# A change to a kernel

A Trainium2 kernel in raw Bass. Each change is traced through the code before it is run; then its result is given, and at the end why.

## The inputs

The reference program's inputs, by name, type and shape:

~~~text
x: float32 [128, 64, 128]
adj: int32 [128, 64, 64]
L0_gnn_W: float32 [128, 128]
L0_gnn_a: float32 [1, 256]
L0_ffn_Wq_pk: float32 [128, 1024]
L0_ffn_pk_keys: float32 [2, 128, 8, 64]
L0_ffn_Wq: float32 [128, 1024]
L0_ffn_keys_table: float32 [131072, 128]
L0_ffn_values_table: float32 [131072, 128]
L0_ffn_Wo: float32 [1024, 128]
L1_gnn_W_msg: float32 [128, 128]
L1_gnn_W_upd: float32 [128, 128]
L1_gnn_bias: float32 [128]
L1_ffn_attention_mask: float32 [8, 1, 1, 2048]
L1_ffn_wr: float32 [128, 1]
L1_ffn_br: float32 [1]
L1_ffn_w1: float32 [128, 512]
L1_ffn_b1: float32 [512]
L1_ffn_w2: float32 [512, 128]
L1_ffn_b2: float32 [128]
~~~

## The kernel

This version passes the check below. Parts that the changes do not touch are left out, as marked.

~~~python
from contextlib import ExitStack
import numpy as np
import concourse.bass as bass
from concourse import mybir
ALU = mybir.AluOpType
ACT = mybir.ActivationFunctionType
AX = mybir.AxisListType
F32 = mybir.dt.float32
U32 = mybir.dt.uint32
U8 = mybir.dt.uint8
I32 = mybir.dt.int32
P = 128
G = 64
D = 128
H = 8
TOPK = 16
NKEY = 128
DK = 64
HID = 512
HC = HID // P
KEPT = 31
SLOTS = 4
ROW_GROUPS = ((0, 5), (5, 11), (11, TOPK))
NG = len(ROW_GROUPS)
SIDE_HEAD = H - 1
SIDE = 5
SIDE_GROUPS = ((SIDE, 9), (9, 13), (13, TOPK))
ROW_BYTES = 2 * D * 4
SP_FETCHES = ([(j, q, q + 32) for j in (0, 1) for q in range(0, P, 32)]
              + [(4, 0, 32), (4, 32, 64), (4, 64, 96), (4, 96, 112)])
ACT_FETCHES = ([(j, q, q + 16) for j in (2, 3) for q in (0, 16)]
               + [(j, q, q + 12) for j in (2, 3) for q in range(32, P, 12)] + [(4, 112, P)])
SP_ROWS = sum(q1 - q0 for _, q0, q1 in SP_FETCHES)
ACT_ROWS = sum(q1 - q0 for _, q0, q1 in ACT_FETCHES)
assert SP_ROWS + ACT_ROWS == SIDE * P
TURNS = H * NG
HALF = HC // 2
QUAD = 4
EPS = 1e-5
NEG_EDGE = -1.0e9
NEG_CAUSAL = -1.0e30
NEG_TAKEN = -3.0e38
GELU_C = 1.5957691216057308
GELU_A = 0.044715
BLOCKS = ((0, 1, 0, 8), (1, 1, 0, 4), (2, 2, 0, 2), (4, 4, 0, 1),
          (0, 1, 8, 8), (1, 1, 4, 4), (2, 2, 2, 3), (4, 4, 1, 2), (8, 8, 0, 1))
CAND = sum(ni * nj for _, ni, _, nj in BLOCKS)
NEAR = sum(ni * nj for _, ni, _, nj in BLOCKS[:4])
PLACE = 2.0 ** 15
class Tile:
    def __init__(self, i, p):
        self.i, self.p, self.n = i, p, i * 2 + p
    def next(self):
        return Tile(self.i, 1) if self.p == 0 else Tile(self.i + 1, 0)
    def prev(self):
        return Tile(self.i, 0) if self.p == 1 else Tile(self.i - 1, 1)
class Steps:
    def __init__(self, eng, sem):
        self.eng, self.sem, self.count = eng, sem, 0
    def mark(self, ins):
        self.count += 1
        ins.then_inc(self.sem, 1)
    def settle(self):
        self.eng.wait_ge(self.sem, self.count)
    def then(self, ins):
        self.mark(ins)
        self.settle()
    def restart(self):
        self.settle()
        self.eng.sem_clear(self.sem)
        self.count = 0
def pool_groups(h):
    return SIDE_GROUPS if h == SIDE_HEAD else ROW_GROUPS
def build(nc, x, adj, gat_wT, gat_a, wq_pk, keysT, wq, table, wo, w_msg, w_upd, bias, wr, br, w1, b1, w2, b2, out):
    TILES = x.shape[0] // P
    ctx = ExitStack()
    with ctx:
        def sb(name, shape, dt=F32):
            return ctx.enter_context(nc.sbuf_tensor(name, shape, dt))
        def bank(name):
            return ctx.enter_context(nc.psum_tensor(name, [P, 4, P], F32))
        def sem(name):
            return ctx.enter_context(nc.semaphore(name))
        def sems(name, n):
            return [sem(f"{name}{i}") for i in range(n)]
        ident = sb("ident", [P, P])
        ident_g = sb("ident_g", [P, G])
        before_g = sb("before_g", [P, G])
        before = sb("before", [P, P])
        causal = sb("causal", [P, P])
        neg_edge = sb("neg_edge", [P, G])
        place_i = sb("place_i", [P, CAND], I32)
        place = sb("place", [P, CAND])
        head_i = sb("head_i", [P, H], I32)
        head_row = sb("head_row", [P, H])
        gat_w_sb = sb("gat_w_sb", [P, D])
        a_cols = sb("a_cols", [P, 2])
        a_left = sb("a_left", [P, P])
        a_right = sb("a_right", [P, P])
        wq_pk_sb = sb("wq_pk_sb", [P, 2 * H * DK])
        keys_sb = sb("keys_sb", [P, H, 2, NKEY])
        wq_sb = sb("wq_sb", [P, H * D])
        wo_sb = sb("wo_sb", [P, H, D])
        w_msg_sb = sb("w_msg_sb", [P, D])
        w_upd_sb = sb("w_upd_sb", [P, D])
        bias_sb = sb("bias_sb", [P, D])
        wr_col = sb("wr_col", [P, 1])
        wr_sb = sb("wr_sb", [P, P])
        br_sb = sb("br_sb", [P, 1])
        w1_sb = sb("w1_sb", [P, HID])
        b1_sb = sb("b1_sb", [P, HC])
        w2_sb = sb("w2_sb", [P, HC, D])
        b2_sb = sb("b2_sb", [P, D])
        x_in = sb("x_in", [P, 2, D])
        adj_in = sb("adj_in", [P, 2, G], I32)
        adj_f = sb("adj_f", [P, 2, P])
        x1 = sb("x1", [P, 2, D])
        qT = sb("qT", [P, 2, H, P])
        row_idx = sb("row_idx", [P, 2, H, TOPK], U32)
        row_w = sb("row_w", [P, 2, H, TOPK])
        out_sb = sb("out_sb", [P, 2, D])
        ln_stats = sb("ln_stats", [P, 4, 6])
        ln_mv = sb("ln_mv", [P, 4, 2])
        ln_ve = sb("ln_ve", [P, 4])
        ln_log = sb("ln_log", [P, 4])
        ln_r0 = sb("ln_r0", [P, 4])
        ln_c = sb("ln_c", [P, 4])
        ln_r = sb("ln_r", [P, 4])
        xn = sb("xn", [P, 4, D])
        xnT = sb("xnT", [P, 4, P])
        gh_sb = sb("gh_sb", [P, D])
        ghT_sb = sb("ghT_sb", [P, P])
        no_edge = sb("no_edge", [P, G], I32)
        edge_raw = sb("edge_raw", [P, G])
        edge = sb("edge", [P, G])
        gat_negmax = sb("gat_negmax", [P, 1])
        gat_sum = sb("gat_sum", [P, 1])
        gat_rsum = sb("gat_rsum", [P, 1])
        gat_p = sb("gat_p", [P, P])
        gat_pT_sb = sb("gat_pT_sb", [P, P])
        qpT = sb("qpT", [P, H, P])
        best = sb("best", [P, 2 * QUAD, 2, TOPK])
        best_u = sb("best_u", [P, QUAD, 2, TOPK], U32)
        left = sb("left", [P, 4, NKEY])
        pair_left = sb("pair_left", [P, QUAD, CAND])
        top_s = sb("top_s", [P, QUAD, TOPK])
        top_u = sb("top_u", [P, QUAD, TOPK], U32)
        top_place = sb("top_place", [P, QUAD, TOPK])
        apart = sb("apart", [P, QUAD, TOPK // 2, CAND])
        row_f = sb("row_f", [P, QUAD, TOPK])
        top_d = sb("top_d", [P, QUAD, TOPK])
        top_e = sb("top_e", [P, QUAD, TOPK])
        top_sum = sb("top_sum", [P, QUAD])
        top_rsum = sb("top_rsum", [P, QUAD])
        rows = sb("rows", [P, SLOTS, TOPK, 2 * D])
        side = sb("side", [P, 2, SIDE, 2 * D])
        side_f = sb("side_f", [P, SIDE])
        side_at = sb("side_at", [SIDE, 2, P], U32)
        table_bytes = table.bitcast(U8).flatten()
        diag = sb("diag", [P, 2, TOPK, P])
        kT_sb = sb("kT_sb", [P, 2, P])
        kv_sb = sb("kv_sb", [P, 4, 2 * D])
        at_sm = sb("at_sm", [P, 2, P])
        at_negmax = sb("at_negmax", [P, 2])
        at_sum = sb("at_sum", [P, 2])
        at_rsum = sb("at_rsum", [P, 2])
        at_p = sb("at_p", [P, 2, P])
        at_pn = sb("at_pn", [P, 2, P])
        at_pT_sb = sb("at_pT_sb", [P, 2, P])
        at_oT_sb = sb("at_oT_sb", [P, H, P])
        x2 = sb("x2", [P, D])
        x3 = sb("x3", [P, D])
        mh_sb = sb("mh_sb", [P, D + 1])
        deg_c = sb("deg_c", [P, 3])
        upd_b = sb("upd_b", [P, D])
        node_sum = sb("node_sum", [P, D])
        wts = sb("wts", [P, G])
        wts_tmp = sb("wts_tmp", [P, G])
        own_w = sb("own_w", [P, 1])
        rank_gt = sb("rank_gt", [P, 1])
        rank_eq = sb("rank_eq", [P, 1])
        rank = sb("rank", [P, 1])
        scale_w = sb("scale_w", [P, 1])
        hid = sb("hid", [P, HC, P])
        hid_q = sb("hid_q", [P, HC, P])
        hid_a = sb("hid_a", [P, HC, P])
        hid_e = sb("hid_e", [P, HC, P])
        hid_g = sb("hid_g", [P, HC, P])
        y_sb = sb("y_sb", [P, D])
        ps_kv = [bank(f"ps_kv{i}") for i in range(2)]
        ps_sim = [bank(f"ps_sim{i}") for i in range(2)]
        ps_at = bank("ps_at")
        ps_c = bank("ps_c")
        ps_hid = bank("ps_hid")
        ps_pair = ctx.enter_context(nc.psum_tensor("ps_pair", [P, 2 * QUAD, G], F32))
        gat_consts_loaded = sem("gat_consts_loaded")
        consts_loaded = sem("consts_loaded")
        consts_made = sem("consts_made")
        consts_spread = sem("consts_spread")
        x_loaded = sems("x_loaded", 2)
        adj_loaded = sems("adj_loaded", 2)
        inputs_used = sem("inputs_used")
        stored = sems("stored", 2)
        var_ready = sems("var_ready", 4)
        rstd_ready = sems("rstd_ready", 4)
        xn_ready = sems("xn_ready", 4)
        xnT_psum = sems("xnT_psum", 4)
        xnT_ready = sems("xnT_ready", 4)
        gat_h = sem("gat_h")
        gat_h_sb = sem("gat_h_sb")
        gat_e = sem("gat_e")
        gat_e_sb = sem("gat_e_sb")
        gat_max = sem("gat_max")
        gat_exp = sem("gat_exp")
        gat_pT = sem("gat_pT")
        gat_pT_done = sem("gat_pT_done")
        gat_o = sem("gat_o")
        q_psum = sem("q_psum")
        q_copied = sem("q_copied")
        sim_ready = sem("sim_ready")
        sim_used = sem("sim_used")
        top_ready = sem("top_ready")
        top_exp = sem("top_exp")
        choice_ready = sem("choice_ready")
        rows_landed = [sems(f"rows_landed{h}_", NG) for h in range(H)]
        side_cols = sem("side_cols")
        side_psum = sem("side_psum")
        side_ready = sem("side_ready")
        sp_landed = sems("sp_landed", 2)
        act_landed = sems("act_landed", 2)
        side_done = sem("side_done")
        side_go = sem("side_go")
        pool_go = sem("pool_go")
        diag_ready = sem("diag_ready")
        kv_done = sem("kv_done")
        kv_copied = sem("kv_copied")
        at_kT = sem("at_kT")
        at_kT_done = sem("at_kT_done")
        at_s = sem("at_s")
        at_max = sem("at_max")
        at_exp = sem("at_exp")
        at_norm = sem("at_norm")
        at_pT = sem("at_pT")
        at_pT_done = sem("at_pT_done")
        at_oT = sem("at_oT")
        at_oT_done = sem("at_oT_done")
        mem_out = sem("mem_out")
        msg_h = sem("msg_h")
        msg_h_sb = sem("msg_h_sb")
        msg_sum = sem("msg_sum")
        ffn_in = sem("ffn_in")
        hid_ready = sem("hid_ready")
        hid_square = sem("hid_square")
        gelu_arg = sem("gelu_arg")
        gelu_exp = sem("gelu_exp")
        gelu_ready = sem("gelu_ready")
        ffn_out = sem("ffn_out")
        out_ready = sem("out_ready")
        vec_steps = sem("vec_steps")
        vec_go = sem("vec_go")
        act_steps = sem("act_steps")
        GAT_CONSTS = [(a_cols[:, :], gat_a), (gat_w_sb[:, :], gat_wT)]
        CONSTS = [
            (wq_pk_sb[:, :], wq_pk), (keys_sb[0:DK, :, 0, :], keysT[0:DK]), (keys_sb[DK:P, :, 1, :], keysT[DK:P]),
            (wq_sb[:, :], wq), (wo_sb[:, :, :], wo.rearrange("(h d) n -> d h n", d=D)),
            (w_msg_sb[:, :], w_msg), (w_upd_sb[:, :], w_upd), (bias_sb[:, :], bias.partition_broadcast(P)),
            (wr_col[:, :], wr), (br_sb[:, :], br.partition_broadcast(P)), (w1_sb[:, :], w1),
            (b1_sb[:, :], b1), (w2_sb[:, :, :], w2.rearrange("(c p) n -> p c n", p=P)),
            (b2_sb[:, :], b2.partition_broadcast(P)),
        ]
        MEMSETS = 10
        POOL_CONSTS = MEMSETS + 3
        SPREAD = 10
        T_NORM0, T_PROJECT, T_EDGES, T_SOFTMAX, T_MIX, T_NORM1, T_QUERIES = 1, 2, 3, 4, 5, 6, 7
        T_WO, T_NORM2, T_MESSAGES, T_SUMS, T_NORM3, T_HIDDEN, T_OUT = 4, 9, 10, 11, 12, 13, 15
        T_SIMS = (8, 9, 11, 13)
        T_MORE_QUERIES = (20, 21)
        T_KEYS = (8, 10, 12, 14)
        T_PAIRS = (12, 16)
        T_SIDE = 20
        T_FETCHES = tuple(range(21))
        def pair_at(prev, t, turn):
            k = turn // 6 - 1
            return (t, k, turn % 6) if k >= 0 else (prev, H // 2 - 1, turn % 6)
        block = ctx.enter_context(nc.Block())
        def addresses(kind, t, j, q0, q1):
            _, picks = nc.values_load_multi_w_load_instructions(
                side_at[j:j + 1, t.p, q0:q1], engines=(kind,), min_val=0, max_val=(H * NKEY * NKEY - 1) * ROW_BYTES,
                skip_runtime_bounds_check_because="it is made of two keys' numbers and a head's")
            return picks
        def fetch(queue, t, j, q, at):
            return queue.dma_start(side[q:q + 1, t.p, j, :].bitcast(U8), table_bytes[bass.ds(at, ROW_BYTES)].unsqueeze(0))
        @block.sync
        def _(sp):
            def load(t):
                sp.dma_start(x_in[:, t.p, :], x[bass.ds(t.n * P, P), :]).then_inc(x_loaded[t.p], 16)
                sp.dma_start(adj_in[:, t.p, :], adj[bass.ds(t.n * P, P), :]).then_inc(adj_loaded[t.p], 16)
            def side_rows(t):
                sp.wait_ge(side_ready, t.n + 1)
                sp.wait_ge(side_done, t.n + 1)
                sp.sem_inc(side_go, 1)
                for j, q0, q1 in SP_FETCHES:
                    picks = addresses(mybir.EngineType.SP, t, j, q0, q1)
                    for q in range(q0, q1):
                        fetch(sp, t, j, q, picks[q - q0]).then_inc(sp_landed[t.p], 16)
            def load_after(t):
                sp.wait_ge(inputs_used, t.n + 1)
                load(Tile(t.i + 1, t.p))
            def store(t):
                sp.wait_ge(out_ready, t.n + 1)
                sp.dma_start(out[bass.ds(t.n * P, P), :], out_sb[:, t.p, :]).then_inc(stored[t.p], 16)
# ... lines 312 to 374 left out
        def _(dve):
            own = Steps(dve, vec_steps)
            mark, then, settle = own.mark, own.then, own.settle
            V = nc.vector
            def norm_stats(t, j, src):
                then(V.bn_stats(ln_stats[:, j, :], src))
                then(V.bn_aggr(ln_mv[:, j, :], ln_stats[:, j, :]))
                V.tensor_scalar(ln_ve[:, j:j + 1], ln_mv[:, j, 1:2], EPS, None, ALU.add).then_inc(var_ready[j], 1)
            def norm_apply(t, j, src):
                ve, r0, c, r = (b[:, j:j + 1] for b in (ln_ve, ln_r0, ln_c, ln_r))
                dve.wait_ge(rstd_ready[j], t.n + 1)
                then(V.scalar_tensor_tensor(c, r0, r0, ve, ALU.mult, ALU.mult))
                then(V.tensor_scalar(c, c, -0.5, 1.5, ALU.mult, ALU.add))
                then(V.tensor_tensor(r, r0, c, ALU.mult))
                V.tensor_scalar(xn[:, j, :], src, ln_mv[:, j, 0:1], r, ALU.subtract, ALU.mult).then_inc(xn_ready[j], 1)
            def scores_max(t, k):
                dve.wait_ge(at_s, t.n * 4 + k + 1)
                then(V.tensor_tensor(at_sm[:, :, :], ps_at[:, 2:4, :],
                                     causal[:, :].unsqueeze(1).to_broadcast([P, 2, P]), ALU.add))
                V.tensor_reduce(at_negmax[:, :], at_sm[:, :, :], AX.X, ALU.max, negate=True).then_inc(at_max, 1)
            def scores_norm(t, k):
                dve.wait_ge(at_exp, t.n * 4 + k + 1)
                then(V.reciprocal(at_rsum[:, :], at_sum[:, :]))
                for b in range(2):
                    ins = V.tensor_scalar(at_pn[:, b, :], at_p[:, b, :], at_rsum[:, b:b + 1], None, ALU.mult)
                ins.then_inc(at_norm, 1)
            def f_norm0(t):
                dve.wait_ge(x_loaded[t.p], (t.i + 1) * 16)
                norm_stats(t, 0, x_in[:, t.p, :])
                norm_apply(t, 0, x_in[:, t.p, :])
            def f_edges(t):
                dve.wait_ge(adj_loaded[t.p], (t.i + 1) * 16)
                mark(V.tensor_scalar(no_edge[:, :], adj_in[:, t.p, :], 0.0, None, ALU.is_equal))
                dve.wait_ge(gat_e_sb, t.n + 1)
                then(V.scalar_tensor_tensor(edge[:, :], edge_raw[:, :], 0.2, edge_raw[:, :], ALU.mult, ALU.max))
                then(V.copy_predicated(edge[:, :], no_edge[:, :], neg_edge[:, :]))
                V.tensor_reduce(gat_negmax[:, :], edge[:, :], AX.X, ALU.max, negate=True).then_inc(gat_max, 1)
            def f_sum(t):
                dve.wait_ge(gat_exp, t.n + 1)
                mark(V.reciprocal(gat_rsum[:, :], gat_sum[:, :]))
            def f_residual(t):
                dve.wait_ge(gat_o, t.n + 1)
                settle()
                then(V.scalar_tensor_tensor(x1[:, t.p, :], ps_c[:, 1, :], gat_rsum[:, :], x_in[:, t.p, :],
                                            ALU.mult, ALU.add))
                norm_stats(t, 1, x1[:, t.p, :])
                norm_apply(t, 1, x1[:, t.p, :])
            def f_adjacency(t):
                for g in range(2):
                    r = slice(g * G, (g + 1) * G)
                    mark(V.tensor_copy(adj_f[r, t.p, r], adj_in[r, t.p, :]))
                settle()
                dve.sem_inc(inputs_used, 1)
            def keys_first(t, q):
                dve.wait_ge(sim_ready, t.n * 4 + q + 1)
                dve.sem_inc(vec_go, 1)
                for c in range(4):
                    e, side = 2 * (q % 2) + c % 2, c // 2
                    mark(V.max(best[:, e, side, 0:8], ps_sim[q % 2][:, c, :]))
                settle()
                for c in range(4):
                    e, side = 2 * (q % 2) + c % 2, c // 2
                    mark(V.match_replace(left[:, c, :], best[:, e, side, 0:8], ps_sim[q % 2][:, c, :], NEG_TAKEN))
# ... lines 438 to 440 left out
                    ins = V.max_index(best_u[:, e, side, 0:8], best[:, e, side, 0:8], ps_sim[q % 2][:, c, :])
                    if c < 3:
                        mark(ins)
                    else:
                        ins.then_inc(sim_used, 1)
                settle()
                for c in range(4):
                    e, side = 2 * (q % 2) + c % 2, c // 2
                    mark(V.max(best[:, e, side, 8:16], left[:, c, :]))
                settle()
                for c in range(4):
                    e, side = 2 * (q % 2) + c % 2, c // 2
                    mark(V.max_index(best_u[:, e, side, 8:16], best[:, e, side, 8:16], left[:, c, :]))
            def pair_scores(t, d):
                settle()
                dve.wait_ge(sim_used, t.n * 4 + 2 * d + 2)
                mark(V.tensor_copy(best[:, QUAD:2 * QUAD, 0, :], best_u[:, :, 0, :]))
                near = ps_pair[:, :, CAND:CAND + 8]
                mark(V.tensor_copy(near[:, 0:QUAD, :], best[:, 0:QUAD, 1, 0:8]))
                mark(V.tensor_scalar(near[:, QUAD:2 * QUAD, :], best_u[:, :, 1, 0:8], float(NKEY), None, ALU.mult))
                then(V.tensor_scalar(best[:, QUAD:2 * QUAD, 1, 8:16], best_u[:, :, 1, 8:16], float(NKEY), None,
                                     ALU.mult))
                at = 0
                for i0, ni, j0, nj in BLOCKS:
                    a = best[:, :, 0, i0:i0 + ni].unsqueeze(3).to_broadcast([P, 2 * QUAD, ni, nj])
                    b = (near[:, :, j0:j0 + nj] if j0 < 8 else best[:, :, 1, j0:j0 + nj]).unsqueeze(2).to_broadcast([P, 2 * QUAD, ni, nj])
                    o = ps_pair[:, :, at:at + ni * nj].rearrange("p e (i j) -> p e i j", i=ni)
                    mark(V.tensor_tensor(o, a, b, ALU.add))
                    at += ni * nj
                settle()
                mark(V.tensor_tensor(ps_pair[:, QUAD:2 * QUAD, 0:CAND], ps_pair[:, QUAD:2 * QUAD, 0:CAND],
                                     place[:, :].unsqueeze(1).to_broadcast([P, QUAD, CAND]), ALU.add))
            def pairs_first(t, d):
                for e in range(QUAD):
                    mark(V.max(top_s[:, e, 0:8], ps_pair[:, e, 0:CAND]))
                settle()
                for e in range(QUAD):
                    mark(V.match_replace(pair_left[:, e, :], top_s[:, e, 0:8], ps_pair[:, e, 0:CAND], NEG_TAKEN))
                for e in range(QUAD):
                    mark(V.max_index(top_u[:, e, 0:8], top_s[:, e, 0:8], ps_pair[:, e, 0:CAND]))
                settle()
            def pairs_rest(t, d):
                for e in range(QUAD):
                    mark(V.max(top_s[:, e, 8:16], pair_left[:, e, :]))
                settle()
                for e in range(QUAD):
                    mark(V.max_index(top_u[:, e, 8:16], top_s[:, e, 8:16], pair_left[:, e, :]))
                V.tensor_tensor(top_d[:, :, :], top_s[:, :, :], top_s[:, :, 0:1].to_broadcast([P, QUAD, TOPK]),
                                ALU.subtract).then_inc(top_ready, 1)
                settle()
                then(V.tensor_scalar(top_place[:, :, :], top_u[:, :, :], PLACE, None, ALU.mult))
            def pair_rows(t, d, half):
                ks = slice(half * 8, half * 8 + 8)
                n = (NEAR, CAND)[half]
                settle()
                then(V.tensor_tensor(
                    apart[:, :, :, 0:n], ps_pair[:, QUAD:2 * QUAD, 0:n].unsqueeze(2).to_broadcast([P, QUAD, 8, n]),
                    top_place[:, :, ks].unsqueeze(3).to_broadcast([P, QUAD, 8, n]), ALU.subtract))
                mark(V.tensor_reduce(row_f[:, :, ks], apart[:, :, :, 0:n], AX.X, ALU.min, apply_absolute_value=True))
            def pair_weights(t, d):
                hs = slice(QUAD * d, QUAD * (d + 1))
                settle()
                mark(V.tensor_tensor(row_idx[:, t.p, hs, :], row_f[:, :, :],
                                     head_row[:, hs].unsqueeze(2).to_broadcast([P, QUAD, TOPK]), ALU.add))
                if SIDE_HEAD // QUAD == d:
                    V.tensor_scalar(side_f[:, :], row_f[:, SIDE_HEAD % QUAD, 0:SIDE],
                                    float(SIDE_HEAD * NKEY * NKEY), None, ALU.add).then_inc(side_cols, 1)
                dve.wait_ge(top_exp, t.n * 2 + d + 1)
                then(V.tensor_reduce(top_sum[:, :], top_e[:, :, :], AX.X, ALU.add))
                then(V.reciprocal(top_rsum[:, :], top_sum[:, :]))
                V.tensor_tensor(row_w[:, t.p, hs, :], top_e[:, :, :],
                                top_rsum[:, :].unsqueeze(2).to_broadcast([P, QUAD, TOPK]),
                                ALU.mult).then_inc(choice_ready, 1)
            def side_addresses(t):
                dve.wait_ge(side_psum, t.n + 1)
                V.tensor_scalar(side_at[:, t.p, :], ps_hid[0:SIDE, 0, :], float(ROW_BYTES), None,
                                ALU.mult).then_inc(side_ready, 1)
            def t_residual(t):
                dve.wait_ge(mem_out, t.n + 1)
                then(V.tensor_tensor(x2[:, :], ps_hid[:, 0, :], x1[:, t.p, :], ALU.add))
                norm_stats(t, 2, x2[:, :])
                norm_apply(t, 2, x2[:, :])
            def t_sums(t):
                dve.wait_ge(msg_sum, t.n + 1)
                deg = ps_c[:, 0, 0:1]
                mark(V.tensor_scalar(deg_c[:, 0:1], deg, 1.0, None, ALU.max))
                mark(V.tensor_scalar(deg_c[:, 1:2], deg, 0.0, None, ALU.is_gt))
                mark(V.tensor_tensor(upd_b[:, :], ps_c[:, 2, :], bias_sb[:, :], ALU.add))
                settle()
                then(V.reciprocal(deg_c[:, 2:3], deg_c[:, 0:1]))
                then(V.tensor_tensor(deg_c[:, 0:1], deg_c[:, 1:2], deg_c[:, 2:3], ALU.mult))
                then(V.scalar_tensor_tensor(node_sum[:, :], ps_c[:, 3, :], deg_c[:, 0:1], upd_b[:, :],
                                            ALU.mult, ALU.add))
                then(V.scalar_tensor_tensor(x3[:, :], node_sum[:, :], 0.0, x2[:, :], ALU.max, ALU.add))
                norm_stats(t, 3, x3[:, :])
                norm_apply(t, 3, x3[:, :])
            def t_hidden(t):
                dve.wait_ge(ffn_in, t.n + 1)
                for half in range(2):
                    cs = slice(half * HALF, (half + 1) * HALF)
                    V.tensor_tensor(hid[:, cs, :], ps_hid[:, cs, :],
                                    b1_sb[:, cs].unsqueeze(2).to_broadcast([P, HALF, P]), ALU.add).then_inc(hid_ready, 1)
                for g in range(2):
                    r = slice(g * G, (g + 1) * G)
                    mark(V.tensor_scalar(wts[r, :], ps_c[r, 1, r], br_sb[r, :], None, ALU.add))
            def t_gelu_arg(t):
                for half in range(2):
                    cs = slice(half * HALF, (half + 1) * HALF)
                    dve.wait_ge(hid_square, t.n * 2 + half + 1)
                    then(V.tensor_tensor(hid_a[:, cs, :], hid_q[:, cs, :], hid[:, cs, :], ALU.mult))
                    V.tensor_scalar(hid_a[:, cs, :], hid_a[:, cs, :], -50.0, -GELU_C, ALU.max,
                                    ALU.mult).then_inc(gelu_arg, 1)
                then(V.scalar_tensor_tensor(wts_tmp[:, :], wts[:, :], 1.0, ident_g[:, :], ALU.mult, ALU.mult,
                                            accum_out=own_w[:, :]))
                then(V.tensor_scalar(wts_tmp[:, :], wts[:, :], own_w[:, :], None, ALU.is_gt, ALU.add,
                                     accum_out=rank_gt[:, :]))
                then(V.scalar_tensor_tensor(wts_tmp[:, :], wts[:, :], own_w[:, :], before_g[:, :], ALU.is_equal,
                                            ALU.mult, accum_out=rank_eq[:, :]))
                then(V.tensor_tensor(rank[:, :], rank_gt[:, :], rank_eq[:, :], ALU.add))
                mark(V.scalar_tensor_tensor(scale_w[:, :], rank[:, :], KEPT - 0.5, own_w[:, :], ALU.is_lt, ALU.mult))
            def t_gelu(t):
                for half in range(2):
                    cs = slice(half * HALF, (half + 1) * HALF)
                    dve.wait_ge(gelu_exp, t.n * 2 + half + 1)
                    then(V.reciprocal(hid_e[:, cs, :], hid_e[:, cs, :]))
                    V.tensor_tensor(hid_g[:, cs, :], hid[:, cs, :], hid_e[:, cs, :], ALU.mult).then_inc(gelu_ready, 1)
            def t_out(t):
                dve.wait_ge(ffn_out, t.n + 1)
                then(V.tensor_tensor(y_sb[:, :], ps_c[:, 2, :], b2_sb[:, :], ALU.add))
                then(V.scalar_tensor_tensor(y_sb[:, :], y_sb[:, :], scale_w[:, :], xn[:, 3, :], ALU.mult, ALU.add))
                dve.wait_ge(stored[t.p], (t.i + 1) * 16)
                V.tensor_tensor(out_sb[:, t.p, :], y_sb[:, :], x3[:, :], ALU.add).then_inc(out_ready, 1)
            def step(prev, t, nxt):
                for turn in range(TURNS):
                    of, k, part = pair_at(prev, t, turn)
                    if of and part == 1:
                        scores_max(of, k)
                        scores_norm(of, k)
                    if nxt:
                        if turn == T_NORM0 - 1: f_norm0(nxt)
                        if turn == T_EDGES: f_edges(nxt)
                        if turn == T_SOFTMAX: f_sum(nxt)
                        if turn == T_MIX: f_residual(nxt)
                    if prev:
                        if turn == T_WO: t_residual(prev)
                        if turn == T_SUMS: t_sums(prev)
                        if turn == T_HIDDEN: t_hidden(prev)
                        if turn == T_HIDDEN + 1:
                            t_gelu_arg(prev)
                            t_gelu(prev)
                        if turn == T_OUT: t_out(prev)
                    if nxt:
                        if turn == T_SUMS: f_adjacency(nxt)
                        for d in range(2):
                            if turn == T_PAIRS[d]: pair_scores(nxt, d)
                            if turn == T_PAIRS[d] + 1: pairs_first(nxt, d)
                            if turn == T_PAIRS[d] + 2:
                                pairs_rest(nxt, d)
                                pair_rows(nxt, d, 0)
                            if turn == T_PAIRS[d] + 3:
                                pair_rows(nxt, d, 1)
                                pair_weights(nxt, d)
                        if turn == T_SIDE: side_addresses(nxt)
                        for q in range(4):
                            if turn == T_KEYS[q]: keys_first(nxt, q)
                            if turn == T_KEYS[q] + 1: keys_rest(nxt, q)
                own.restart()
            def begin(t):
                f_norm0(t)
                f_edges(t)
                f_sum(t)
                f_residual(t)
                f_adjacency(t)
                dve.wait_ge(consts_loaded, 16 * len(CONSTS))
                V.tensor_copy(wr_sb[:, :], wr_col[:, 0:1].to_broadcast([P, P])).then_inc(consts_spread, 1)
                dve.wait_ge(consts_spread, SPREAD)
                for d in range(2):
                    for q in (2 * d, 2 * d + 1):
                        keys_first(t, q)
                        keys_rest(t, q)
                    pair_scores(t, d)
                    pairs_first(t, d)
                    pairs_rest(t, d)
                    pair_rows(t, d, 0)
                    pair_rows(t, d, 1)
                    pair_weights(t, d)
                side_addresses(t)
                own.restart()
            def end(t):
                scores_max(t, H // 2 - 1)
                scores_norm(t, H // 2 - 1)
                t_residual(t)
                t_sums(t)
                t_hidden(t)
                t_gelu_arg(t)
                t_gelu(t)
                t_out(t)
            dve.wait_ge(consts_made, POOL_CONSTS)
            dve.wait_ge(gat_consts_loaded, 16 * len(GAT_CONSTS))
            V.tensor_copy(a_left[:, :], a_cols[:, 0:1].to_broadcast([P, P])).then_inc(consts_spread, 1)
            V.tensor_copy(a_right[:, :], a_cols[:, 1:2].to_broadcast([P, P])).then_inc(consts_spread, 1)
            V.tensor_scalar(place[:, :], place_i[:, :], PLACE, None, ALU.mult).then_inc(consts_spread, 1)
            V.tensor_scalar(head_row[:, :], head_i[:, :], float(NKEY * NKEY), None, ALU.mult).then_inc(consts_spread, 1)
            for g in range(2):
                r = slice(g * G, (g + 1) * G)
                V.tensor_copy(ident_g[r, :], ident[r, r]).then_inc(consts_spread, 1)
                V.tensor_copy(before_g[r, :], before[r, r]).then_inc(consts_spread, 1)
            V.memset(causal[G:P, 0:G], NEG_CAUSAL).then_inc(consts_spread, 1)
            first, last = Tile(0, 0), Tile(TILES // 2 - 1, 1)
            begin(first)
            step(None, first, first.next())
            with dve.Fori(0, TILES // 2 - 1) as i:
                step(Tile(i, 0), Tile(i, 1), Tile(i + 1, 0))
                step(Tile(i, 1), Tile(i + 1, 0), Tile(i + 1, 1))
            step(last.prev(), last, None)
            end(last)
        @block.scalar
        def _(act):
            own = Steps(act, act_steps)
            A = nc.scalar
            def rstd(t, j):
                act.wait_ge(var_ready[j], t.n + 1)
                own.then(A.activation(ln_log[:, j:j + 1], ln_ve[:, j:j + 1], ACT.Ln))
                A.activation(ln_r0[:, j:j + 1], ln_log[:, j:j + 1], ACT.Exp, scale=-0.5).then_inc(rstd_ready[j], 1)
            def copy_xnT(t, j):
                act.wait_ge(xnT_psum[j], t.n + 1)
                A.copy(xnT[:, j, :], ps_c[:, 0, :]).then_inc(xnT_ready[j], 1)
            def diagonals(t, h, group, between=None):
                j0, j1 = ROW_GROUPS[group]
                q = q1 = 0
                if between:
                    tf, n = between
                    if n == 0:
                        act.wait_ge(side_ready, tf.n + 1)
                        act.wait_ge(side_done, tf.n + 1)
                        act.sem_inc(side_go, 1)
                    jf, q, q1 = ACT_FETCHES[n]
                    q0, picks = q, addresses(mybir.EngineType.Activation, tf, jf, q, q1)
                if group == 0 and h % QUAD == 0:
                    act.wait_ge(choice_ready, t.n * 2 + h // QUAD + 1)
                for j in range(j0, j1):
                    ins = A.activation(diag[:, h % 2, j, :], ident[:, :], ACT.Copy, scale=row_w[:, t.p, h, j:j + 1])
                    if j1 == TOPK and j == j1 - 1:
                        ins.then_inc(diag_ready, 1)
                    upto = q1 if j == j1 - 1 else min(q1, q + 2)
                    for q in range(q, upto):
                        fetch(act, tf, jf, q, picks[q - q0]).then_inc(act_landed[tf.p], 16)
                    q = upto
            def copy_kv(t, h):
                act.wait_ge(kv_done, t.n * H + h + 1 + SLOTS)
                A.copy(kv_sb[:, h % 4, :], ps_kv[h % 2][:, 0:2, :].rearrange("p a b -> p (a b)")).then_inc(kv_copied, 1)
            def copy_kT(t, k):
                act.wait_ge(at_kT, t.n * 4 + k + 1)
                A.copy(kT_sb[:, :, :], ps_at[:, 0:2, :]).then_inc(at_kT_done, 1)
            def scores_exp(t, k):
                act.wait_ge(at_max, t.n * 4 + k + 1)
                for b in range(2):
                    ins = A.activation(at_p[:, b, :], at_sm[:, b, :], ACT.Exp, bias=at_negmax[:, b:b + 1],
                                       accum_out=at_sum[:, b:b + 1])
                ins.then_inc(at_exp, 1)
            def copy_pT(t, k):
                act.wait_ge(at_pT, t.n * 4 + k + 1)
                A.copy(at_pT_sb[:, :, :], ps_at[:, 0:2, :]).then_inc(at_pT_done, 1)
            def copy_oT(t, k):
                act.wait_ge(at_oT, t.n * 4 + k + 1)
                A.copy(at_oT_sb[:, 2 * k:2 * k + 2, :], ps_at[:, 2:4, :]).then_inc(at_oT_done, 1)
            def f_copies(t):
                act.wait_ge(gat_h, t.n + 1)
                own.mark(A.copy(ghT_sb[:, :], ps_c[:, 2, :]))
                A.copy(gh_sb[:, :], ps_c[:, 1, :]).then_inc(gat_h_sb, 1)
            def f_edges(t):
                act.wait_ge(gat_e, t.n + 1)
                for g in range(2):
                    r = slice(g * G, (g + 1) * G)
                    ins = A.copy(edge_raw[r, :], ps_c[r, 3, r])
                ins.then_inc(gat_e_sb, 1)
                act.wait_ge(gat_max, t.n + 1)
                for g in range(2):
                    r = slice(g * G, (g + 1) * G)
                    ins = A.activation(gat_p[r, r], edge[r, :], ACT.Exp, bias=gat_negmax[r, :],
                                       accum_out=gat_sum[r, :])
                ins.then_inc(gat_exp, 1)
            def f_softmax(t):
                act.wait_ge(gat_pT, t.n + 1)
                A.copy(gat_pT_sb[:, :], ps_c[:, 0, :]).then_inc(gat_pT_done, 1)
            def f_queries(t, part, u):
                act.wait_ge(q_psum, t.n * 4 + part + 1)
                if part < 2:
                    dst, s = qpT[:, 4 * part:4 * part + 4, :], 1.0
                else:
                    dst, s = qT[:, t.p, 4 * (part - 2):4 * (part - 2) + 4, :], float(D) ** -0.5
                A.mul(dst, ps_sim[part % 2][:, :, :], s).then_inc(q_copied, 1)
            def top_exps(t, d):
                act.wait_ge(top_ready, t.n * 2 + d + 1)
                A.activation(top_e[:, :, :], top_d[:, :, :], ACT.Exp).then_inc(top_exp, 1)
            def t_messages(t):
                act.wait_ge(msg_h, t.n + 1)
                A.copy(mh_sb[:, 0:D], ps_c[:, 1, :]).then_inc(msg_h_sb, 1)
            def t_square(t, half):
                act.wait_ge(hid_ready, t.n * 2 + half + 1)
                cs = slice(half * HALF, (half + 1) * HALF)
                own.then(A.activation(hid_q[:, cs, :], hid[:, cs, :], ACT.Square))
                A.activation(hid_q[:, cs, :], hid_q[:, cs, :], ACT.Copy, bias=1.0, scale=GELU_A).then_inc(hid_square, 1)
            def t_exp(t, half):
                act.wait_ge(gelu_arg, t.n * 2 + half + 1)
                cs = slice(half * HALF, (half + 1) * HALF)
                own.then(A.activation(hid_e[:, cs, :], hid_a[:, cs, :], ACT.Exp))
                A.activation(hid_e[:, cs, :], hid_e[:, cs, :], ACT.Copy, bias=1.0).then_inc(gelu_exp, 1)
            def step(prev, t, nxt):
                for turn in range(TURNS):
                    h, group = divmod(turn, NG)
                    if h + 1 < H:
                        diagonals(t, h + 1, group, (t, T_FETCHES.index(turn)) if turn in T_FETCHES else None)
                    elif nxt:
                        diagonals(nxt, 0, group)
                    of, k, part = pair_at(prev, t, turn)
                    if of:
                        if part == 0: copy_kT(of, k)
                        if part == 1: scores_exp(of, k)
                        if part == 2: copy_pT(of, k)
                        if part == 3: copy_oT(of, k)
                    if group == NG - 1:
                        copy_kv(t, h)
                    if nxt:
                        if turn == T_NORM0 - 1: rstd(nxt, 0)
                        if turn == T_NORM0: copy_xnT(nxt, 0)
                        if turn == T_PROJECT: f_copies(nxt)
                        if turn == T_EDGES: f_edges(nxt)
                        if turn == T_SOFTMAX: f_softmax(nxt)
                        if turn == T_MIX: rstd(nxt, 1)
                        if turn == T_NORM1: copy_xnT(nxt, 1)
                        if turn == T_QUERIES:
                            f_queries(nxt, 0, 0)
                            f_queries(nxt, 1, 1)
                    if prev:
                        if turn == T_WO: rstd(prev, 2)
                        if turn == T_NORM2: copy_xnT(prev, 2)
                        if turn == T_MESSAGES: t_messages(prev)
                        if turn == T_SUMS: rstd(prev, 3)
                        if turn == T_NORM3: copy_xnT(prev, 3)
                        if turn == T_HIDDEN:
                            t_square(prev, 0)
                            t_square(prev, 1)
                        if turn == T_HIDDEN + 1:
                            t_exp(prev, 0)
                            t_exp(prev, 1)
                    if nxt:
                        for part in (2, 3):
                            if turn == T_MORE_QUERIES[part - 2]: f_queries(nxt, part, part + 2)
                        for d in range(2):
                            if turn == T_PAIRS[d] + 2: top_exps(nxt, d)
                own.restart()
            def begin(t):
                rstd(t, 0)
                copy_xnT(t, 0)
                f_copies(t)
                f_edges(t)
                f_softmax(t)
                rstd(t, 1)
                copy_xnT(t, 1)
                f_queries(t, 0, 0)
                f_queries(t, 1, 1)
                for d in range(2):
                    top_exps(t, d)
                    if d == 0:
                        for group in range(NG):
                            diagonals(t, 0, group)
                f_queries(t, 2, 4)
                f_queries(t, 3, 5)
                own.restart()
            def end(t):
                copy_kT(t, H // 2 - 1)
                scores_exp(t, H // 2 - 1)
                copy_pT(t, H // 2 - 1)
                copy_oT(t, H // 2 - 1)
                rstd(t, 2)
                copy_xnT(t, 2)
                t_messages(t)
                rstd(t, 3)
                copy_xnT(t, 3)
                t_square(t, 0)
                t_square(t, 1)
                t_exp(t, 0)
                t_exp(t, 1)
            A.preload_act_table_set("natural_log_exp_and_others")
            act.wait_ge(consts_made, POOL_CONSTS)
            first, last = Tile(0, 0), Tile(TILES // 2 - 1, 1)
            begin(first)
            step(None, first, first.next())
            with act.Fori(0, TILES // 2 - 1) as i:
                step(Tile(i, 0), Tile(i, 1), Tile(i + 1, 0))
                step(Tile(i, 1), Tile(i + 1, 0), Tile(i + 1, 1))
            step(last.prev(), last, None)
            end(last)
        @block.tensor
        def _(pe):
            T = nc.tensor
            def mm(out, lhsT, rhs, start=True, stop=True):
                return T.matmul(out, lhsT, rhs, start=start, stop=stop)
            def turn_xn(t, j):
                pe.wait_ge(xn_ready[j], t.n + 1)
                T.transpose(ps_c[:, 0, :], xn[:, j, :], ident[:, :]).then_inc(xnT_psum[j], 1)
# ... lines 843 to 861 left out
            def turn_k(t, k, first=False):
                pe.wait_ge(kv_copied, t.n * H + 2 * k + 2 + 2)
                if not first:
                    pe.wait_ge(at_oT_done, t.n * 4 + k)
                for b in range(2):
                    ins = T.transpose(ps_at[:, b, :], kv_sb[:, (2 * k + b) % 4, 0:D], ident[:, :])
                ins.then_inc(at_kT, 1)
            def scores(t, k):
                pe.wait_ge(q_copied, t.n * 4 + 4)
                pe.wait_ge(at_kT_done, t.n * 4 + k + 1)
                for b in range(2):
                    ins = mm(ps_at[:, 2 + b, :], qT[:, t.p, 2 * k + b, :], kT_sb[:, b, :])
                ins.then_inc(at_s, 1)
            def turn_p(t, k):
                pe.wait_ge(at_norm, t.n * 4 + k + 1)
                for b in range(2):
                    ins = T.transpose(ps_at[:, b, :], at_pn[:, b, :], ident[:, :])
                ins.then_inc(at_pT, 1)
            def attend(t, k):
                pe.wait_ge(at_pT_done, t.n * 4 + k + 1)
                for b in range(2):
                    ins = mm(ps_at[:, 2 + b, :], kv_sb[:, (2 * k + b) % 4, D:2 * D], at_pT_sb[:, b, :])
                ins.then_inc(at_oT, 1)
            def f_project(t):
                pe.wait_ge(xnT_ready[0], t.n + 1)
                mm(ps_c[:, 1, :], xnT[:, 0, :], gat_w_sb[:, :])
                mm(ps_c[:, 2, :], gat_w_sb[:, :], xnT[:, 0, :]).then_inc(gat_h, 1)
            def f_edges(t):
                pe.wait_ge(gat_h_sb, t.n + 1)
                mm(ps_c[:, 3, :], ghT_sb[:, :], a_left[:, :], stop=False)
                mm(ps_c[:, 3, :], a_right[:, :], ghT_sb[:, :], start=False).then_inc(gat_e, 1)
            def f_softmax(t):
                pe.wait_ge(gat_exp, t.n + 1)
                T.transpose(ps_c[:, 0, :], gat_p[:, :], ident[:, :]).then_inc(gat_pT, 1)
            def f_mix(t):
                pe.wait_ge(gat_pT_done, t.n + 1)
                mm(ps_c[:, 1, :], gat_pT_sb[:, :], gh_sb[:, :]).then_inc(gat_o, 1)
            def f_queries(t, part, first=False):
                if part < 2:
                    pe.wait_ge(xnT_ready[1], t.n + 1)
                    if not first:
                        pe.wait_ge(q_copied, t.n * 4 - 1 + part)
                else:
                    pe.wait_ge(sim_used, t.n * 4 + part + 1)
                w = wq_pk_sb if part < 2 else wq_sb
                for c in range(4):
                    n = 4 * (part % 2) + c
                    ins = mm(ps_sim[part % 2][:, c, :], w[:, n * P:(n + 1) * P], xnT[:, 1, :])
                ins.then_inc(q_psum, 1)
            def similarities(t, q):
                if q < 2:
                    pe.wait_ge(q_copied, t.n * 4 + 2)
                else:
                    pe.wait_ge(sim_used, t.n * 4 + q - 1)
                for side in range(2):
                    chunk = 4 * side + q
                    ins = mm(ps_sim[q % 2][:, 2 * side:2 * side + 2, :].rearrange("p a b -> p (a b)"),
                             qpT[:, chunk, :], keys_sb[:, chunk, :, :].rearrange("p a b -> p (a b)"))
                ins.then_inc(sim_ready, 1)
            def turn_side(t):
                pe.wait_ge(side_cols, t.n + 1)
                T.transpose(ps_hid[0:SIDE, 0, :], side_f[:, :], ident[:, :]).then_inc(side_psum, 1)
            def t_wo(t, behind):
                pe.wait_ge(at_oT_done, t.n * 4 + 4)
                pe.wait_ge(side_ready, t.n + 1 + behind)
                for h in range(H):
                    ins = mm(ps_hid[:, 0, :], at_oT_sb[:, h, :], wo_sb[:, h, :], start=h == 0, stop=h == H - 1)
                ins.then_inc(mem_out, 1)
            def t_messages(t):
                pe.wait_ge(xnT_ready[2], t.n + 1)
                mm(ps_c[:, 2, :], xnT[:, 2, :], w_upd_sb[:, :])
                mm(ps_c[:, 1, :], xnT[:, 2, :], w_msg_sb[:, :]).then_inc(msg_h, 1)
            def t_sums(t):
                pe.wait_ge(msg_h_sb, t.n + 1)
                mm(ps_c[:, 3, :], adj_f[:, t.p, :], mh_sb[:, 0:D])
                mm(ps_c[:, 0, 0:1], adj_f[:, t.p, :], mh_sb[:, D:D + 1]).then_inc(msg_sum, 1)
            def t_hidden(t):
                pe.wait_ge(xnT_ready[3], t.n + 1)
                mm(ps_c[:, 1, :], wr_sb[:, :], xnT[:, 3, :])
                for c in range(HC):
                    ins = mm(ps_hid[:, c, :], w1_sb[:, c * P:(c + 1) * P], xnT[:, 3, :])
                ins.then_inc(ffn_in, 1)
            def t_out(t):
                for c in range(HC):
                    if c % HALF == 0:
                        pe.wait_ge(gelu_ready, t.n * 2 + c // HALF + 1)
                    ins = mm(ps_c[:, 2, :], hid_g[:, c, :], w2_sb[:, c, :], start=c == 0, stop=c == HC - 1)
                ins.then_inc(ffn_out, 1)
            def step(prev, t, nxt):
# ... lines 951 to 999 left out
            def end(t):
                turn_k(t, H // 2 - 1)
                scores(t, H // 2 - 1)
                turn_p(t, H // 2 - 1)
                attend(t, H // 2 - 1)
                t_wo(t, 0)
                turn_xn(t, 2)
                t_messages(t)
                t_sums(t)
                turn_xn(t, 3)
                t_hidden(t)
                t_out(t)
# ... lines 1012 to 1025 left out
def layout(x, adj, L0_gnn_W, L0_gnn_a, L0_ffn_Wq_pk, L0_ffn_pk_keys, L0_ffn_Wq, L0_ffn_keys_table,
# ... lines 1027 to 1032 left out
    return {
# ... lines 1034 to 1038 left out
        "wr": c(L1_ffn_wr), "br": c(L1_ffn_br), "w1": c(L1_ffn_w1),
        "b1": c(np.asarray(L1_ffn_b1).reshape(HC, P).T), "w2": c(L1_ffn_w2), "b2": c(L1_ffn_b2),
    }
def kernel(**inputs):
# ... lines 1043 to 1049 left out
    args = [nc.dram_tensor(k, a.shape, mybir.dt.from_np(a.dtype), kind="ExternalInput").ap()
            for k, a in arrays.items()]
    out = nc.dram_tensor("out_dram", (shape[0] * shape[1], shape[2]), F32, kind="ExternalOutput").ap()
# ... lines 1053 to 1056 left out
~~~

## The check

Each version is built for the chip and then run in the instruction-level simulator with its race detector on. The run must end, and the outputs must be finite and agree with the reference within bounds. A version can fail by a data race, a semaphore race, a deadlock, NaN or inf, wrong values, a read of memory that it has not written, or a refusal by the build. The simulator fills memory that was never written with NaN and refuses most reads of bytes that still belong to an earlier tile.

## Change 1, to the kernel above

~~~diff
--- before.py
+++ after.py
@@ -181,7 +181,6 @@
         rank_eq = sb("rank_eq", [P, 1])
         rank = sb("rank", [P, 1])
         scale_w = sb("scale_w", [P, 1])
-        hid = sb("hid", [P, HC, P])
         hid_q = sb("hid_q", [P, HC, P])
         hid_a = sb("hid_a", [P, HC, P])
         hid_e = sb("hid_e", [P, HC, P])
@@ -192,6 +191,7 @@
         ps_at = bank("ps_at")
         ps_c = bank("ps_c")
         ps_hid = bank("ps_hid")
+        hid = ps_hid
         ps_pair = ctx.enter_context(nc.psum_tensor("ps_pair", [P, 2 * QUAD, G], F32))
         gat_consts_loaded = sem("gat_consts_loaded")
         consts_loaded = sem("consts_loaded")
@@ -538,7 +538,7 @@
                 dve.wait_ge(ffn_in, t.n + 1)
                 for half in range(2):
                     cs = slice(half * HALF, (half + 1) * HALF)
-                    V.tensor_tensor(hid[:, cs, :], ps_hid[:, cs, :],
+                    V.tensor_tensor(hid[:, cs, :], hid[:, cs, :],
                                     b1_sb[:, cs].unsqueeze(2).to_broadcast([P, HALF, P]), ALU.add).then_inc(hid_ready, 1)
                 for g in range(2):
                     r = slice(g * G, (g + 1) * G)
@@ -546,7 +546,7 @@
             def t_gelu_arg(t):
                 for half in range(2):
                     cs = slice(half * HALF, (half + 1) * HALF)
-                    dve.wait_ge(hid_square, t.n * 2 + half + 1)
+                    dve.wait_ge(hid_square, t.n * 2 + 2)
                     then(V.tensor_tensor(hid_a[:, cs, :], hid_q[:, cs, :], hid[:, cs, :], ALU.mult))
                     V.tensor_scalar(hid_a[:, cs, :], hid_a[:, cs, :], -50.0, -GELU_C, ALU.max,
                                     ALU.mult).then_inc(gelu_arg, 1)
@@ -737,7 +737,7 @@
                 act.wait_ge(msg_h, t.n + 1)
                 A.copy(mh_sb[:, 0:D], ps_c[:, 1, :]).then_inc(msg_h_sb, 1)
             def t_square(t, half):
-                act.wait_ge(hid_ready, t.n * 2 + half + 1)
+                act.wait_ge(hid_ready, t.n * 2 + 2)
                 cs = slice(half * HALF, (half + 1) * HALF)
                 own.then(A.activation(hid_q[:, cs, :], hid[:, cs, :], ACT.Square))
                 A.activation(hid_q[:, cs, :], hid_q[:, cs, :], ACT.Copy, bias=1.0, scale=GELU_A).then_inc(hid_square, 1)
~~~

### Trace

1. The diff, in order.
   - The SBUF buffer `hid` ([P, 4, 128] fp32, 2 KiB per partition) is removed.
   - `hid = ps_hid` makes the name an alias of a PSUM bank, [P, 4, P] fp32, exactly 2 KiB.
   - `t_hidden` on Vector now adds the bias in place in that bank.
   - `t_gelu_arg` waits for `hid_square` at `t.n * 2 + 2` in both halves.
   - `t_square` on Scalar waits for `hid_ready` at `t.n * 2 + 2` in both halves.

2. Name and shape. HC = 512 // 128 = 4, so `hid[:, cs, :]` with cs 0:2 and 2:4 fits [P, 4, P]. The alias stands after `ps_hid = bank("ps_hid")`, and its printed uses are all inside later closures. SBUF shrinks by 2 KiB and no PSUM bank is added.

3. Are the operands legal? The Trainium skill's PSUM page allows a Vector instruction one tensor input from PSUM and requires 4-byte writes.
   - Bias add: `hid` in PSUM, `b1_sb` in SBUF, fp32 output.
   - `hid_q` times `hid`: one PSUM input.
   - `hid` times `hid_e`: one PSUM input.
   - Scalar's Square: one PSUM input, SBUF output.

   The in-place add reads and writes the same elements in the same order, with no shifted overlap. GpSimd and DMA touch `hid` in no printed line.

4. Can Vector and Scalar meet in the bank? The skill's PSUM page calls any two engines in one bank and quadrant a collision, disjoint columns and reads included. For tile n = 0, Vector adds half 0 (`hid_ready` 1), then half 1 (`hid_ready` 2). Scalar needs 2 before either Square, so both adds have finished. Vector next reads `ps_c` for `wts`, a different bank. Its next `hid` read needs `hid_square` 2. Each Square goes through `own.then`, which settles before the Copy that increments `hid_square`, so both bank reads are complete at 2. From there Scalar's `t_exp` touches only `hid_a` and `hid_e`. For n = 5 both thresholds are 12, reached only by that tile's second increment. The two widened waits keep the engines apart.

5. Do the wider waits form a cycle? Vector issues both adds in `t_hidden` at turn 13 without waiting for Scalar between them. Scalar runs `t_square(prev, 0)` and `(prev, 1)` at turn 13, both needing only those adds. Vector's `t_gelu_arg` is at turn 14. Turn 13 has part 1, where `scores_max` and `scores_norm` precede `t_hidden`, and `scores_exp` precedes `t_square` on Scalar. `end` has the same order. Each semaphore has a single incrementing engine, with no clear in a printed line, so no wait gains a second way to be met.

6. Bank lifetime: does Tensor overwrite `hid` before `t_gelu` reads it? The printed writers of `ps_hid` are `turn_side`, `t_wo` and `t_hidden`. The middle of Tensor's `step` is left out, so its placement must come from waits. `turn_side(nxt)` needs `side_cols`, incremented by Vector in `pair_weights(nxt, 1)` at turn 16 + 3 = 19. Vector reaches turn 19 only after `t_out(prev)` at turn 15, which waits for `ffn_out`. Tensor must therefore have issued `t_out(prev)` first, and that holds `pe.wait_ge(gelu_ready, t.n * 2 + c // HALF + 1)` for c = 0 and c = 2. At value 2n + 2 both final `hid` reads are complete. The argument reads are complete too, through `then`, and Scalar's reads through `hid_square`.

7. The remaining writers. `t_wo` waits for `side_ready`, beyond the side transpose. In the last step `nxt` is None, so `end(last)` goes to `t_wo(last, 0)`. Could it precede `t_out(prev)`? It needs `at_oT_done` at n * 4 + 4, whose last pair goes through Vector's `scores_max` in `end`, after all of Vector's step; Vector cannot get there without the previous `ffn_out`. The first step has `prev` None and no hidden activations.

8. Does the old content of the bank still reach Vector correctly? `t_residual` reads `ps_hid[:, 0, :]` before `x2`, statistics and `xn_ready[2]`; Tensor's `t_hidden` depends on that chain through `xnT_ready[3]`. Each hidden matmul defaults to `start=True` and nothing accumulates across the bias add. Vector writes leave has_written bits alone, and `t_wo` restarts at h == 0, so no stale activation is added.

9. Vector's read after its own write: the add and the `hid_a` multiply are separated by `hid_ready`, Scalar, then `hid_square`, all completion increments. Values stay fp32 with the same arithmetic.

10. Weighing: no fault follows from the printed lines. The riskiest new access is the late `hid` read in `t_gelu` against `turn_side` of the next tile, closed by the `gelu_ready` waits in Tensor's `t_out`. The forecast is a pass.

Verdict before the run: it passes the check (chance of passing: 93 in 100).

### Result

The version passed the check. It also gave the right result on a Trainium2 chip.

## Why change 1 passed

A near version failed with a data race:

~~~text
PsumBankConflict: PSUM bank conflict (core 0): Activation READ(ps_hid) and the earlier DVE WRITE(ps_hid) both use PSUM bank 6, partitions 0-31, and nothing orders them: the earlier instruction is DVE instruction #532 and engine Activation is only synchronized with DVE instructions through #531.
Prior Instruction I-8546 : DVE TensorTensor out=[dt.float32@ps_hid_set+256:[[512, 128], [1, 256]]] in=[dt.float32@ps_hid_set+256:[[512, 128], [1, 256]], dt.float32@b1_sb_set+2:[[4, 128], [1, 2], [0, 128]]] op=AluOpType.add  update:S[hid_ready]++1
[cut]
~~~

From that version to this one:

~~~diff
--- before.py
+++ after.py
@@ -547,5 +547,5 @@
                 for half in range(2):
                     cs = slice(half * HALF, (half + 1) * HALF)
-                    dve.wait_ge(hid_square, t.n * 2 + half + 1)
+                    dve.wait_ge(hid_square, t.n * 2 + 2)
                     then(V.tensor_tensor(hid_a[:, cs, :], hid_q[:, cs, :], hid[:, cs, :], ALU.mult))
                     V.tensor_scalar(hid_a[:, cs, :], hid_a[:, cs, :], -50.0, -GELU_C, ALU.max,
@@ -738,5 +738,5 @@
                 A.copy(mh_sb[:, 0:D], ps_c[:, 1, :]).then_inc(msg_h_sb, 1)
             def t_square(t, half):
-                act.wait_ge(hid_ready, t.n * 2 + half + 1)
+                act.wait_ge(hid_ready, t.n * 2 + 2)
                 cs = slice(half * HALF, (half + 1) * HALF)
                 own.then(A.activation(hid_q[:, cs, :], hid[:, cs, :], ACT.Square))
~~~

`hid` is now the `ps_hid` bank, so halves that used to lie in separate SBUF columns share one PSUM bank. The place most easily broken is Vector's second bias add against Scalar's first Square. `act.wait_ge(hid_ready, t.n * 2 + 2)` closes it: each of the two adds increments `hid_ready` once, so Scalar starts only after both.

The near version waited for `t.n * 2 + half + 1`. Its message names the add at offset 256 with `b1_sb_set+2`, which is half 1, as DVE #532, and says Activation is synchronized only through #531. That fits the one increment of half 0. The message cuts off before Scalar's instruction; it is likely the Square of half 0. Both use bank 6, partitions 0-31, although the halves are disjoint columns.

`dve.wait_ge(hid_square, t.n * 2 + 2)` guards the mirror case, Vector's half 0 multiply reading while Scalar squares half 1. No run shows a version with only that wait narrow.

The rule comes from the message and from the skill's PSUM page: two engines may not use one bank and quadrant at once, reads against reads included. Before the change `hid` lay in SBUF, where a wait per half was enough.

The trace in hindsight. The forecast was right. Step 4 decided it: both adds finish before either Square, and both Squares settle before Vector reads again, at 2 for tile 0 and 12 for tile 5. Steps 6 and 7 rest on waits because Tensor's `step` is left out; the `side_cols`, `ffn_out` and `gelu_ready` chain holds in the printed code. Step 7 follows `t_wo` only in `end`; in the loop the same argument runs through `scores_max` at turn 1 of the next step. The pass and the chip run settle the doubt about the longer life of `ps_hid`.

To carry over. When an SBUF buffer handed between Vector and Scalar in halves is moved into one PSUM bank, check that each wait covers every access the other engine makes to that bank and quadrant, since a wait per half no longer separates them.
